# Second layer norm: row statistics rebuilt from accumulator outputs and spread over VectorE, ScalarE and GpSimd

A Trainium2 kernel in raw Bass, reviewed for correctness before it was run.

## The reference

~~~python
import numpy as np
import jax
import jax.numpy as jnp
def _softmax(x, axis=-1):
    return jax.nn.softmax(x, axis=axis)
def _gelu(x):
    return jax.nn.gelu(x, approximate=True)
def _silu(x):
    return jax.nn.silu(x)
def _sigmoid(x):
    return jax.nn.sigmoid(x)
def _layernorm(x, axis=-1, eps=1e-05):
    m = jnp.mean(x, axis=axis, keepdims=True)
    v = jnp.var(x, axis=axis, keepdims=True)
    return (x - m) / jnp.sqrt(v + eps)
def _scatter_add(tgt, idx, src, axis=0):
    return tgt.at[idx].add(src)
def _segment_sum(src, seg, n):
    return jax.ops.segment_sum(src, seg, n)
kernel_name = 'mk_seq_postln_d1_jaxref_r2_a62a91'
def setup_inputs(seed: int=0):
    np.random.seed(seed)
    _w = jnp.asarray
    def _L0_attn_setup():
        import jax, jax.numpy as jnp
        import numpy as np
        B, L, H, P = (4, 2048, 512, 128)
        def _bin_op(ei, ej):
            A_i, Bu_i = ei
            A_j, Bu_j = ej
            return (A_j * A_i, A_j * Bu_i + Bu_j)
        def _s5(x, log_real, imag, B_real, B_imag, C_real, C_imag, D, log_Delta):
            Lam = jax.lax.complex(-jnp.exp(log_real), imag)
            B_tilde = jax.lax.complex(B_real, B_imag)
            C_tilde = jax.lax.complex(C_real, C_imag)
            Delta = jnp.exp(log_Delta)
            Lambda_bar = jnp.exp(Lam * Delta)
            Lam_safe = jnp.where(jnp.abs(Lam) < 1e-06, jnp.full_like(Lam, 1e-06), Lam)
            B_bar = ((Lambda_bar - 1.0) / Lam_safe)[:, None] * B_tilde
            Bu = x.astype(jnp.complex64) @ B_bar.T
            La = jnp.broadcast_to(Lambda_bar[None, None, :], Bu.shape)
            _, xs = jax.lax.associative_scan(_bin_op, (La, Bu), axis=1)
            ys = jnp.real(xs @ C_tilde.T) + D * x
            return jax.nn.gelu(ys, approximate=False)
        key = jax.random.key(seed)
        ks = jax.random.split(key, 17)
        std_b = 1.0 / H ** 0.5
        std_c = 1.0 / P ** 0.5
        d = {'x': jax.random.normal(ks[0], (B, L, H), dtype=jnp.float32)}
        for i, pfx in enumerate(['fwd', 'bwd']):
            o = 1 + 8 * i
            d[pfx + '_log_real'] = jax.random.normal(ks[o], (P,)) * 0.5
            d[pfx + '_imag'] = jax.random.normal(ks[o + 1], (P,))
            d[pfx + '_B_real'] = jax.random.normal(ks[o + 2], (P, H)) * std_b
            d[pfx + '_B_imag'] = jax.random.normal(ks[o + 3], (P, H)) * std_b
            d[pfx + '_C_real'] = jax.random.normal(ks[o + 4], (H, P)) * std_c
            d[pfx + '_C_imag'] = jax.random.normal(ks[o + 5], (H, P)) * std_c
            d[pfx + '_D'] = jnp.ones((H,), dtype=jnp.float32)
            d[pfx + '_log_Delta'] = jnp.zeros((P,), dtype=jnp.float32)
        return d
    _L0_attn_in = _L0_attn_setup()
    def _L0_ffn_setup():
        import jax, jax.numpy as jnp
        import numpy as np
        EPS = 1e-05
        @jax.custom_vjp
        def ste_quantize(w):
            scale = jnp.maximum(jnp.mean(jnp.abs(w)), EPS)
            return jnp.clip(jnp.round(w / scale), -1.0, 1.0)
        def _ste_fwd(w):
            return (ste_quantize(w), None)
        def _ste_bwd(_, g):
            return (g,)
        ste_quantize.defvjp(_ste_fwd, _ste_bwd)
        key = jax.random.key(seed)
        k1, k2 = jax.random.split(key)
        x = jax.random.normal(k1, (8, 4096, 512), dtype=jnp.float32)
        weight = jax.random.normal(k2, (512, 512), dtype=jnp.float32) * 0.02
        return {'x': x, 'weight': weight}
    _L0_ffn_in = _L0_ffn_setup()
    _d = {'L0_attn_x': _L0_attn_in['x'], 'L0_attn_fwd_log_real': _L0_attn_in['fwd_log_real'], 'L0_attn_fwd_imag': _L0_attn_in['fwd_imag'], 'L0_attn_fwd_B_real': _L0_attn_in['fwd_B_real'], 'L0_attn_fwd_B_imag': _L0_attn_in['fwd_B_imag'], 'L0_attn_fwd_C_real': _L0_attn_in['fwd_C_real'], 'L0_attn_fwd_C_imag': _L0_attn_in['fwd_C_imag'], 'L0_attn_fwd_D': _L0_attn_in['fwd_D'], 'L0_attn_fwd_log_Delta': _L0_attn_in['fwd_log_Delta'], 'L0_attn_bwd_log_real': _L0_attn_in['bwd_log_real'], 'L0_attn_bwd_imag': _L0_attn_in['bwd_imag'], 'L0_attn_bwd_B_real': _L0_attn_in['bwd_B_real'], 'L0_attn_bwd_B_imag': _L0_attn_in['bwd_B_imag'], 'L0_attn_bwd_C_real': _L0_attn_in['bwd_C_real'], 'L0_attn_bwd_C_imag': _L0_attn_in['bwd_C_imag'], 'L0_attn_bwd_D': _L0_attn_in['bwd_D'], 'L0_attn_bwd_log_Delta': _L0_attn_in['bwd_log_Delta'], 'L0_ffn_weight': _L0_ffn_in['weight']}
    _x0 = _d['L0_attn_x']
    _d['L0_attn_x'] = jax.random.normal(jax.random.fold_in(jax.random.key(seed), 1), (4, 2048, 512), dtype=_x0.dtype)
    del _x0
    return _d
def reference(L0_attn_x, L0_attn_fwd_log_real, L0_attn_fwd_imag, L0_attn_fwd_B_real, L0_attn_fwd_B_imag, L0_attn_fwd_C_real, L0_attn_fwd_C_imag, L0_attn_fwd_D, L0_attn_fwd_log_Delta, L0_attn_bwd_log_real, L0_attn_bwd_imag, L0_attn_bwd_B_real, L0_attn_bwd_B_imag, L0_attn_bwd_C_real, L0_attn_bwd_C_imag, L0_attn_bwd_D, L0_attn_bwd_log_Delta, L0_ffn_weight):
    def _L0_attn_ref(x, fwd_log_real, fwd_imag, fwd_B_real, fwd_B_imag, fwd_C_real, fwd_C_imag, fwd_D, fwd_log_Delta, bwd_log_real, bwd_imag, bwd_B_real, bwd_B_imag, bwd_C_real, bwd_C_imag, bwd_D, bwd_log_Delta):
        import jax, jax.numpy as jnp
        import numpy as np
        B, L, H, P = (4, 2048, 512, 128)
        def _bin_op(ei, ej):
            A_i, Bu_i = ei
            A_j, Bu_j = ej
            return (A_j * A_i, A_j * Bu_i + Bu_j)
        def _s5(x, log_real, imag, B_real, B_imag, C_real, C_imag, D, log_Delta):
            Lam = jax.lax.complex(-jnp.exp(log_real), imag)
            B_tilde = jax.lax.complex(B_real, B_imag)
            C_tilde = jax.lax.complex(C_real, C_imag)
            Delta = jnp.exp(log_Delta)
            Lambda_bar = jnp.exp(Lam * Delta)
            Lam_safe = jnp.where(jnp.abs(Lam) < 1e-06, jnp.full_like(Lam, 1e-06), Lam)
            B_bar = ((Lambda_bar - 1.0) / Lam_safe)[:, None] * B_tilde
            Bu = x.astype(jnp.complex64) @ B_bar.T
            La = jnp.broadcast_to(Lambda_bar[None, None, :], Bu.shape)
            _, xs = jax.lax.associative_scan(_bin_op, (La, Bu), axis=1)
            ys = jnp.real(xs @ C_tilde.T) + D * x
            return jax.nn.gelu(ys, approximate=False)
        y_f = _s5(x, fwd_log_real, fwd_imag, fwd_B_real, fwd_B_imag, fwd_C_real, fwd_C_imag, fwd_D, fwd_log_Delta)
        x_flip = jnp.flip(x, axis=1)
        y_b = _s5(x_flip, bwd_log_real, bwd_imag, bwd_B_real, bwd_B_imag, bwd_C_real, bwd_C_imag, bwd_D, bwd_log_Delta)
        return y_f + jnp.flip(y_b, axis=1)
    def _L0_ffn_ref(x, weight):
        import jax, jax.numpy as jnp
        import numpy as np
        EPS = 1e-05
        @jax.custom_vjp
        def ste_quantize(w):
            scale = jnp.maximum(jnp.mean(jnp.abs(w)), EPS)
            return jnp.clip(jnp.round(w / scale), -1.0, 1.0)
        def _ste_fwd(w):
            return (ste_quantize(w), None)
        def _ste_bwd(_, g):
            return (g,)
        ste_quantize.defvjp(_ste_fwd, _ste_bwd)
        w_ternary = ste_quantize(weight)
        scale = jnp.maximum(jnp.mean(jnp.abs(weight)), EPS)
        return jnp.einsum('bsi,oi->bso', x, w_ternary * scale)
    x = L0_attn_x
    x = _layernorm(x + _L0_attn_ref(x, L0_attn_fwd_log_real, L0_attn_fwd_imag, L0_attn_fwd_B_real, L0_attn_fwd_B_imag, L0_attn_fwd_C_real, L0_attn_fwd_C_imag, L0_attn_fwd_D, L0_attn_fwd_log_Delta, L0_attn_bwd_log_real, L0_attn_bwd_imag, L0_attn_bwd_B_real, L0_attn_bwd_B_imag, L0_attn_bwd_C_real, L0_attn_bwd_C_imag, L0_attn_bwd_D, L0_attn_bwd_log_Delta), axis=-1)
    x = _layernorm(x + _L0_ffn_ref(x, L0_ffn_weight), axis=-1)
    return x
_drawn_inputs = setup_inputs
def setup_inputs(seed=0):
    import zlib
    import numpy as np
    out = dict(_drawn_inputs(seed))
    spreads = {'L0_attn_fwd_D': (1.0, 0.2),
     'L0_attn_fwd_log_Delta': (0.0, 0.1),
     'L0_attn_bwd_D': (1.0, 0.2),
     'L0_attn_bwd_log_Delta': (0.0, 0.1)}
    factors = {}
    for name, (base, spread) in spreads.items():
        noise = np.random.default_rng([zlib.crc32(name.encode()), seed]).standard_normal(out[name].shape)
        drawn = base * np.exp(spread * noise) if base else spread * noise
        out[name] = jnp.asarray(drawn.astype(out[name].dtype))
    for name, factor in factors.items():
        out[name] = (out[name] * factor).astype(out[name].dtype)
    return out
~~~

## The kernel before

This version passed the check below.

Parts that the change does not touch are left out, as marked.

~~~python
import concourse.bass as bass
from concourse import mybir
from contextlib import ExitStack
import numpy as np
P = 128
NB, L, H = 4, 2048, 512
T = 512
NK = L // T
HB = H // P
TB = T // P
EPS = 1e-5
LAM_MIN = 1e-6
MAGIC = 12582912.0
TWO_PI = 2 * np.pi
PI_1 = float(np.float32(6.28125))
PI_2 = float(np.float32(TWO_PI - PI_1))
PI_3 = float(np.float32(TWO_PI - PI_1 - PI_2))
PI_DOWN = float(np.nextafter(np.float32(np.pi), np.float32(0)))
F_, B_ = 0, 1
def build(nc, x_d, bt_d, ct_d, wt_d, d_d, par_d, out_d):
    f32, f32r = mybir.dt.float32, mybir.dt.float32r
    ALU = mybir.AluOpType
    ACT = mybir.ActivationFunctionType
    AX = mybir.AxisListType.X
    ctx = ExitStack()
    with ctx:
        def sb(name, shape, dt=f32):
            return ctx.enter_context(nc.sbuf_tensor(name, [P] + shape, dt))
        def sem(name):
            return ctx.enter_context(nc.semaphore(name))
        x_a = sb("x_a", [HB, T])
        x_hi = sb("x_hi", [2, HB, T], f32r)
        x_lo = sb("x_lo", [2, HB, T], f32r)
        x_b = sb("x_b", [HB, T])
        bt_hi = sb("bt_hi", [HB, 4, P], f32r)
        bt_lo = sb("bt_lo", [HB, 4, P], f32r)
        ct = sb("ct", [4, H])
        wc = sb("wc", [HB, H], f32r)
        d_sb = sb("d_sb", [2, HB])
        tab_in = sb("tab_in", [2, 2, T])
        tab_out = sb("tab_out", [2, 2, T])
        v_f = sb("v_f", [NK, 2, T])
        st_b = sb("st_b", [NK, 2, T])
        v_b = sb("v_b", [2, T])
        z = sb("z", [2, T])
        st_f = sb("st_f", [2, T])
        prod = sb("prod", [2, 2, T])
        y = sb("y", [2 * HB, T])
        s = sb("s", [HB, T])
        s_hi = sb("s_hi", [HB, T], f32r)
        s_lo = sb("s_lo", [HB, T], f32r)
        s_t = sb("s_t", [2, H])
        w = sb("w", [TB, H])
        sums = sb("sums", [2, TB])
        stats = sb("stats", [TB, 6])
        mean_sum = sb("mean_sum", [TB])
        mean_gap = sb("mean_gap", [TB])
        sq_sum = sb("sq_sum", [TB])
        gap_sq = sb("gap_sq", [TB])
        mean_sq = sb("mean_sq", [TB])
        var_e = sb("var_e", [TB])
        neg_mean = sb("neg_mean", [TB])
        rstd = sb("rstd", [TB])
        shift = sb("shift", [TB])
        ident = sb("ident", [P])
        ones = sb("ones", [P])
        small = sb("small", [64])
        minus_half = sb("minus_half", [TB])
        rho = sb("rho", [2])
        scale = sb("scale", [1])
        pu = ctx.enter_context(nc.psum_tensor("pu", [P, 2, 2, T], f32))
        py = ctx.enter_context(nc.psum_tensor("py", [P, 4, T], f32))
        bt_loaded, ct_loaded, wt_loaded, par_loaded = map(sem, (
            "bt_loaded", "ct_loaded", "wt_loaded", "par_loaded"))
        consts_ready, ident_ready = sem("consts_ready"), sem("ident_ready")
        bt_hi_ready, bt_lo_ready = sem("bt_hi_ready"), sem("bt_lo_ready")
        ct_ready = sem("ct_ready")
        exps_ready, decay_ready, theta_ready = sem("exps_ready"), sem("decay_ready"), sem("theta_ready")
        first_sincos, modulus_ready, inverse_ready = map(sem, ("first_sincos", "modulus_ready", "inverse_ready"))
        gain_ready, table_products = sem("gain_ready"), sem("table_products")
        exponent_ready = sem("exponent_ready")
        phase_ready, sincos_ready = sem("phase_ready"), sem("sincos_ready")
        abs_sums, mean_abs, thresholds = sem("abs_sums"), sem("mean_abs"), sem("thresholds")
        ternary_ready, row_means, wc_ready = sem("ternary_ready"), sem("row_means"), sem("wc_ready")
        means_copied = sem("means_copied")
        setup_step, pool_step = sem("setup_step"), sem("pool_step")
        xa_loaded = sem("xa_loaded")
        x_hi_ready, x_lo_ready = sem("x_hi_ready"), sem("x_lo_ready")
        u_done = sem("u_done")
        in_products = sem("in_products")
        zb_ready, outb_products = sem("zb_ready"), sem("outb_products")
        rotated = sem("rotated")
        xb_loaded = sem("xb_loaded")
        zf_ready, outf_products = sem("zf_ready"), sem("outf_products")
        y_done, y_read = sem("y_done"), sem("y_read")
        gelu_ready, s_added = sem("gelu_ready"), sem("s_added")
        s_hi_ready, s_lo_ready = sem("s_hi_ready"), sem("s_lo_ready")
        t_done, t_copied, t_squared = sem("t_done"), sem("t_copied"), sem("t_squared")
        ff_done, w_ready = sem("ff_done"), sem("w_ready")
        stats_ready = sem("stats_ready")
        halves_read, gap_squared, sq_ready = sem("halves_read"), sem("gap_squared"), sem("sq_ready")
        var_ready, rstd_ready, shift_ready = sem("var_ready"), sem("rstd_ready"), sem("shift_ready")
        eps_var = sem("eps_var")
        final_ready, stored = sem("final_ready"), sem("stored")
        def first(b):
            return isinstance(b, int) and b == 0
        def last(b):
            return isinstance(b, int) and b == NB
        def chunk_a(b, k):
            return NK * b + k
        def chunk_b(b, k):
            return NK * (b - 1) + k
        def ahead(b, k):
            return last(b) and 0 < k < NK
        def outputs(b, k):
            here = range(HB if ahead(b, k) else 0, 2 * HB)
            return here, range(HB if ahead(b, k + 1) else 0)
        def following(b, k):
            return (b, k + 1) if k < NK - 1 else (b + 1, 0)
        def slot(b, pos):
            return pos + (b % 2) * (NK - 1 - 2 * pos)
        def rotations(b, k):
            if first(b):
                return 3 * k - 1 if k else 0
            begun = 3 * NK + 1 + 4 * NK * (b - 1)
            if last(b):
                return begun + k
            return begun + (4 * k - 1 if k else 0)
        def out_f_done(b, k):
            return rotations(b, k) + (3 if k == NK - 1 else 1 if last(b) or k == 0 else 2)
        def start(eng, *sems):
            for x in sems:
                eng.sem_inc(x, 16 if x is stored else 1)
        def steps(eng, step):
            for k in range(NK):
                step(0, k)
            with eng.Fori(1, NB) as b:
# ... lines 138 to 144 left out
        phase = y[:, HB:2 * HB, :].rearrange("p (d c) t -> p d c t", d=2)
        means = s_t[:, 0, :]
        th_hi = sb("th_hi", [2], f32r)
        lam_re, is_small, keep, lam_im = small[:, 22:24], small[:, 24:26], small[:, 26:28], small[:, 28:30]
# ... lines 149 to 179 left out
        def _(pe):
# ... lines 181 to 206 left out
            def y_products(b, k, directions=(F_, B_)):
                n = chunk_b(b, k)
                for d in directions:
# ... lines 210 to 215 left out
                    for h in range(HB):
                        if d == B_ and ahead(b, k):
                            acc = pu[:, h // 2, h % 2, :]
                        else:
                            acc = py[:, h, :]
                            if d == F_ and h < 2:
                                pe.wait_ge(w_ready, 1 + TB * n - 1 + h)
                            elif d == F_:
                                pe.wait_ge(t_squared, 1 + TB * n - 3 + h)
                            else:
                                pe.wait_ge(y_read, 2 * HB * n + h + 1)
# ... lines 227 to 232 left out
            def feed_forward(b, k):
# ... lines 234 to 238 left out
                def transpose(t):
                    if t >= 2:
                        pe.wait_ge(t_squared, 1 + TB * n + t - 1)
                    for h in range(HB):
                        mm = nc.tensor.transpose(py[:, 2 + t % 2, P * h:P * h + P], s[:, h, P * t:P * t + P],
                                                 ident[:, :])
                    mm.then_inc(t_done, 1)
                def high(t):
                    if t >= 2:
                        pe.wait_ge(w_ready, 1 + TB * n + t - 1)
                    for h in range(HB):
                        nc.tensor.matmul(py[:, t % 2, :], s_hi[:, h, P * t:P * t + P], wc[:, h, :],
# ... lines 251 to 305 left out
        def _(act):
            start(act, t_squared, stored)
            act.wait_ge(theta_ready, 1)
            nc.scalar.activation(small[:, 60:62], small[:, 56:58], ACT.Sin)
            nc.scalar.activation(small[:, 58:60], small[:, 62:64], ACT.Sin, scale=-1.0).then_inc(first_sincos, 1)
            act.wait_ge(bt_loaded, 16)
            nc.scalar.activation(bt_hi[:, :, :, :], bt_raw, ACT.Copy).then_inc(bt_hi_ready, 1)
            def tables_setup():
                for d in (F_, B_):
                    act.wait_ge(phase_ready, d + 1)
                    nc.scalar.activation(tab_out[:, d, 1, :], phase[:, d, 0, :], ACT.Sin)
                    nc.scalar.activation(tab_out[:, d, 0, :], phase[:, d, 1, :], ACT.Sin, scale=-1.0)\
                      .then_inc(sincos_ready, 1)
                    if d == F_:
                        act.wait_ge(gain_ready, 1)
                    act.wait_ge(sincos_ready, d + 1)
                    nc.scalar.activation(phase[:, d, 0, :], tab_out[:, d, 1, :], ACT.Identity, scale=gain[:, 2 + d:3 + d])
                    nc.scalar.activation(phase[:, d, 1, :], tab_out[:, d, 1, :], ACT.Identity, scale=gain[:, d:d + 1])\
                      .then_inc(table_products, 1)
            def weights_setup():
                act.wait_ge(wt_loaded, 16)
                nc.scalar.activation(ternary, wt_raw, ACT.Abs, accum_out=small[:, 40:41]).then_inc(abs_sums, 1)
                act.wait_ge(ct_loaded, 32)
                for c in (1, 3):
                    neg = nc.scalar.activation(ct[:, c, :], ct[:, c, :], ACT.Copy, scale=-1.0)
                neg.then_inc(ct_ready, 1)
            def x_high(b, k):
                if not (first(b) and k < 2):
                    act.wait_ge(u_done, 2 * (chunk_a(b, k) - 1))
                act.wait_ge(xa_loaded, 16 * (chunk_a(b, k) + 1))
                for h in range(HB):
                    nc.scalar.activation(x_hi[:, k % 2, h, :], x_a[:, h, :], ACT.Copy).then_inc(x_hi_ready, 1)
            def final(b, k):
                n = chunk_b(b, k)
                act.wait_ge(shift_ready, n + 1)
                halves = 2 if last(b) and k == NK - 1 else 1
                rows = TB // halves
                for i in range(halves):
# ... lines 344 to 347 left out
                    fin.then_inc(final_ready, 1)
                    act.wait_ge(final_ready, n + 1 + i)
                    act.dma_start(out_d[bass.ds(n, 1), P * ts[0]:P * (ts[-1] + 1), :]
                                  .rearrange("o (t p) h -> p (o t) h", p=P), w[:, ts[0]:ts[-1] + 1, :])\
                       .then_inc(stored, 16)
            x_high(0, 0)
            def step(b, k):
                if first(b) and k == 0:
                    tables_setup()
                if not first(b):
                    n = chunk_b(b, k)
                    def s_high(h):
                        act.wait_ge(s_added, 1 + 2 * HB * n + HB + h + 1)
                        nc.scalar.activation(s_hi[:, h, :], s[:, h, :], ACT.Copy).then_inc(s_hi_ready, 1)
                    def gelu(n, j):
                        act.wait_ge(y_read, 2 * HB * n + j + 1)
                        nc.scalar.activation(y[:, j, :], y[:, j, :], ACT.Gelu).then_inc(gelu_ready, 1)
                    here, early = outputs(b, k)
                    for j in here:
                        if k and j == (6 if last(b) else 0 if k == NK - 1 else 2):
                            final(b, k - 1)
                        gelu(n, j)
                        if j >= HB + 2:
                            s_high(j - HB - 2)
                    s_high(HB - 2)
                    s_high(HB - 1)
                if not last(b):
                    x_high(*following(b, k))
                if first(b) and k == 0:
                    weights_setup()
                if first(b) and k == NK - 1:
                    act.wait_ge(row_means, 1)
                    nc.scalar.activation(means, py[:, 1, :], ACT.Copy).then_inc(means_copied, 1)
                if not first(b):
                    for t in range(TB):
                        act.wait_ge(t_done, TB * n + t + 1)
                        act.wait_ge(w_ready, 1 + TB * n + max(t - 1, 0))
                        bank = py[:, 2 + t % 2, :]
                        nc.scalar.activation(s_t[:, t % 2, :], bank, ACT.Copy,
                                             accum_out=sums[:, 0, t:t + 1]).then_inc(t_copied, 1)
                        act.wait_ge(t_copied, TB * n + t + 1)
                        nc.scalar.activation(bank, bank, ACT.Square,
                                             accum_out=sums[:, 1, t:t + 1]).then_inc(t_squared, 1)
                    for j in early:
                        gelu(n + 1, j)
                    if k == NK - 1:
                        final(b, k)
            steps(act, step)
        @block.gpsimd
        def _(pool):
            start(pool, s_added)
            count = [0]
            def link(ins):
                count[0] += 1
                ins.then_inc(pool_step, 1)
                pool.wait_ge(pool_step, count[0])
            nc.gpsimd.memset(minus_half[:, :], -0.5)
            link(nc.gpsimd.memset(small[:, 44:48], float(np.e)))
            pool.wait_ge(par_loaded, 16)
            nc.gpsimd.tensor_tensor(small[:, 8:12], small[:, 44:48], small[:, 0:4], ALU.pow).then_inc(exps_ready, 1)
            nc.gpsimd.memset(ones[:, :], 1.0 / H).then_inc(consts_ready, 1)
            nc.gpsimd.memset(ident[:, :], 0.0).then_inc(ident_ready, 1)
            pool.wait_ge(ident_ready, 1)
            nc.gpsimd.affine_select(out=ident[:, :], in_=ident[:, :], compare_op=ALU.not_equal, fill=1.0,
                                    base=0, pattern=[[-1, P]], channel_multiplier=1).then_inc(ident_ready, 1)
            def tt(out, a, b_, op):
                link(nc.gpsimd.tensor_tensor(out, a, b_, op))
            def ts(out, a, s1, s2, op1, op2=None):
                link(nc.gpsimd.tensor_scalar(out, a, s1, s2, op1, op2) if op2 else
                     nc.gpsimd.tensor_scalar(out, a, s1, s2, op1))
            def modulus_setup():
                pool.wait_ge(exps_ready, 1)
                tt(lam_re, small[:, 8:10], small[:, 8:10], ALU.mult)
                tt(is_small, small[:, 4:6], small[:, 4:6], ALU.mult)
                tt(is_small, is_small, lam_re, ALU.add)
                ts(is_small, is_small, LAM_MIN ** 2, None, ALU.is_lt)
                ts(keep, is_small, -1.0, 1.0, ALU.mult, ALU.add)
                ts(is_small, is_small, LAM_MIN, None, ALU.mult)
                tt(lam_re, small[:, 8:10], keep, ALU.mult)
                tt(lam_re, is_small, lam_re, ALU.subtract)
                tt(lam_im, small[:, 4:6], keep, ALU.mult)
                tt(modulus, lam_re, lam_re, ALU.mult)
                tt(temp, lam_im, lam_im, ALU.mult)
                nc.gpsimd.tensor_tensor(modulus, modulus, temp, ALU.add).then_inc(modulus_ready, 1)
            def gain_setup():
                pool.wait_ge(first_sincos, 1)
                pool.wait_ge(decay_ready, 1)
                tt(lr, small[:, 58:60], rho[:, :], ALU.mult)
                tt(li, small[:, 60:62], rho[:, :], ALU.mult)
                ts(lr, lr, -1.0, None, ALU.add)
                tt(gain[:, 0:2], lr, lam_re, ALU.mult)
                tt(temp, li, lam_im, ALU.mult)
                tt(gain[:, 0:2], gain[:, 0:2], temp, ALU.add)
                tt(gain[:, 2:4], li, lam_re, ALU.mult)
                tt(temp, lr, lam_im, ALU.mult)
                tt(gain[:, 2:4], gain[:, 2:4], temp, ALU.subtract)
                pool.wait_ge(inverse_ready, 1)
                nc.gpsimd.tensor_tensor(gain[:, 0:2], gain[:, 0:2], modulus, ALU.mult)
                nc.gpsimd.tensor_tensor(gain[:, 2:4], gain[:, 2:4], modulus, ALU.mult).then_inc(gain_ready, 1)
            modulus_setup()
            pool.wait_ge(exponent_ready, 1)
            nc.gpsimd.tensor_tensor(rho[:, :], small[:, 44:46], small[:, 12:14], ALU.pow).then_inc(decay_ready, 1)
            def weights_low(d):
                pool.wait_ge(bt_hi_ready, 1)
                c = slice(2 * d, 2 * d + 2)
                nc.gpsimd.tensor_tensor(bt_lo[:, :, c, :], bt_raw[:, :, c, :], bt_hi[:, :, c, :].bitcast(f32),
                                        ALU.subtract).then_inc(bt_lo_ready, 1)
            def ternary_setup():
                pool.wait_ge(thresholds, 1)
                link(nc.gpsimd.tensor_scalar(ternary, wt_raw, small[:, 41:42], None, ALU.is_gt))
            def ternary_end():
                link(nc.gpsimd.tensor_scalar(wt_raw, wt_raw, small[:, 42:43], None, ALU.is_lt))
                nc.gpsimd.tensor_tensor(ternary, ternary, wt_raw, ALU.subtract).then_inc(ternary_ready, 1)
            def centre_setup():
                pool.wait_ge(means_copied, 1)
                for h in range(HB):
                    nc.gpsimd.tensor_tensor(wc[:, h, :], ternary[:, h, :], means, ALU.subtract)\
                      .then_inc(wc_ready, 1)
            def x_low(b, k):
                for h in range(HB):
                    pool.wait_ge(x_hi_ready, HB * chunk_a(b, k) + h + 1)
                    nc.gpsimd.tensor_tensor(x_lo[:, k % 2, h, :], x_a[:, h, :], x_hi[:, k % 2, h, :].bitcast(f32),
                                            ALU.subtract)\
                      .then_inc(x_lo_ready, 1)
            def norm_factors(b, k):
                n = chunk_b(b, k)
                pool.wait_ge(var_ready, n + 1)
                nc.gpsimd.tensor_tensor(rstd[:, :], var_e[:, :], minus_half[:, :], ALU.pow).then_inc(rstd_ready, 1)
                pool.wait_ge(rstd_ready, n + 1)
                nc.gpsimd.tensor_tensor(shift[:, :], neg_mean[:, :], rstd[:, :], ALU.mult).then_inc(shift_ready, 1)
            weights_low(F_)
            gain_setup()
            x_low(0, 0)
            weights_low(B_)
            def step(b, k):
                if not first(b):
                    here, early = outputs(b, k)
                    if k and not last(b):
                        norm_factors(b, k - 1)
                    n = chunk_b(b, k)
                    def s_low(h):
                        pool.wait_ge(s_hi_ready, HB * n + h + 1)
                        nc.gpsimd.tensor_tensor(s_lo[:, h, :], s[:, h, :], s_hi[:, h, :].bitcast(f32),
                                                ALU.subtract).then_inc(s_lo_ready, 1)
                    def add(n, j):
                        h = j % HB
                        if j == 0:
                            pool.wait_ge(xb_loaded, 16 * (n + 1))
                            pool.wait_ge(ff_done, 1 + TB * n)
                        pool.wait_ge(gelu_ready, 2 * HB * n + j + 1)
                        if j >= HB:
                            pool.wait_ge(s_added, 1 + 2 * HB * n + h + 1)
                        nc.gpsimd.tensor_tensor(s[:, h, :], (x_b if j < HB else s)[:, h, :], y[:, j, :],
                                                ALU.add).then_inc(s_added, 1)
                    for j in here:
                        add(n, j)
                    for h in range(HB):
                        s_low(h)
                if first(b) and k == NK - 1:
                    centre_setup()
                if not last(b):
# ... lines 509 to 513 left out
                if not first(b):
                    for j in early:
                        add(n + 1, j)
                    if k == NK - 1 or last(b):
                        norm_factors(b, k)
            steps(pool, step)
        @block.vector
        def _(dve):
            start(dve, w_ready)
            count = [0]
            def link(ins):
# ... lines 525 to 527 left out
            V = nc.vector
            def tables_setup():
                jv = z
                link(V.memset(st_f[:, 0, :], 1.0))
                link(V.tensor_tensor_scan(jv[:, 0, :], st_f[:, 0, :], st_f[:, 0, :], 0.0, ALU.mult, ALU.add))
                link(V.tensor_copy(jv[:, 1, ::-1], jv[:, 0, :]))
                dve.wait_ge(exps_ready, 1)
# ... lines 535 to 539 left out
                turns, th_lo = small[:, 16:18], small[:, 20:22]
                link(V.tensor_scalar(turns, theta, 1 / TWO_PI, MAGIC, ALU.mult, ALU.add))
                link(V.tensor_scalar(turns, turns, MAGIC, None, ALU.subtract))
                for part in (PI_1, PI_2, PI_3):
                    link(V.scalar_tensor_tensor(out=theta, in0=turns, scalar=-part, in1=theta,
                                                op0=ALU.mult, op1=ALU.add))
                first_sin, first_cos = small[:, 56:58], small[:, 62:64]
                link(V.tensor_scalar(first_sin, theta, PI_DOWN, -PI_DOWN, ALU.min, ALU.max))
                link(V.scalar_tensor_tensor(out=first_cos, in0=first_sin, scalar=-1.0, in1=first_sin,
                                            op0=ALU.mult, op1=ALU.max))
                V.tensor_scalar(first_cos, first_cos, float(np.pi / 2), None, ALU.subtract).then_inc(theta_ready, 1)
                link(V.tensor_copy(th_hi[:, :], theta))
                link(V.tensor_tensor(th_lo, theta, th_hi[:, :].bitcast(f32), ALU.subtract))
                for d in (F_, B_):
                    ph, q = phase[:, d, 0, :], phase[:, d, 1, :]
                    link(V.tensor_scalar(ph, jv[:, d, :], th_hi[:, d:d + 1].bitcast(f32), None, ALU.mult))
                    link(V.tensor_scalar(q, jv[:, d, :], theta[:, d:d + 1], 1 / TWO_PI, ALU.mult, ALU.mult))
                    link(V.tensor_scalar(q, q, MAGIC, MAGIC, ALU.add, ALU.subtract))
                    link(V.scalar_tensor_tensor(out=ph, in0=q, scalar=-PI_1, in1=ph, op0=ALU.mult, op1=ALU.add))
                    link(V.scalar_tensor_tensor(out=ph, in0=q, scalar=-PI_2, in1=ph, op0=ALU.mult, op1=ALU.add))
                    link(V.scalar_tensor_tensor(out=ph, in0=jv[:, d, :], scalar=th_lo[:, d:d + 1], in1=ph,
                                                op0=ALU.mult, op1=ALU.add))
                    link(V.tensor_scalar(ph, ph, PI_DOWN, -PI_DOWN, ALU.min, ALU.max))
                    link(V.scalar_tensor_tensor(out=q, in0=ph, scalar=-1.0, in1=ph, op0=ALU.mult, op1=ALU.max))
                    V.tensor_scalar(q, q, float(np.pi / 2), None, ALU.subtract).then_inc(phase_ready, 1)
                    if d == F_:
                        dve.wait_ge(modulus_ready, 1)
                        V.reciprocal(modulus, modulus).then_inc(inverse_ready, 1)
            def tab_in_setup(d):
# ... lines 569 to 572 left out
                V.scalar_tensor_tensor(out=tab_in[:, d, 0, :], in0=cos, scalar=gain[:, d:d + 1],
                                       in1=phase[:, d, 0, :], op0=ALU.mult, op1=ALU.add)
                link(V.scalar_tensor_tensor(out=tab_in[:, d, 1, :], in0=cos, scalar=gain[:, 2 + d:3 + d],
                                            in1=phase[:, d, 1, :], op0=ALU.mult, op1=ALU.subtract))
            def ternary_setup():
                dve.wait_ge(mean_abs, 1)
                link(V.tensor_scalar(scale[:, :], py[:, 0, 0:1], 1.0 / H, EPS, ALU.mult, ALU.max))
                link(V.tensor_scalar(small[:, 41:42], scale[:, :], 0.5, None, ALU.mult))
                V.tensor_scalar(small[:, 42:43], scale[:, :], -0.5, None, ALU.mult).then_inc(thresholds, 1)
            def wide(table):
                return table.to_broadcast([P, 2, T])
            def rotate_in(b, k, d, done):
                n = 2 * chunk_a(b, k) + d
                dve.wait_ge(rotated, done)
                dve.wait_ge(u_done, n + 1)
                V.tensor_tensor(prod[:, 0, :, :], pu[:, d, :, :], wide(tab_in[:, d, 0:1, :]), ALU.mult)
# ... lines 589 to 595 left out
                else:
                    re, im = v_b[:, 0, :], v_b[:, 1, :]
                V.tensor_tensor(re, prod[:, 0, 0, :], pu[:, d, 1, :], ALU.subtract)
                V.tensor_tensor(im, prod[:, 0, 1, :], pu[:, d, 0, :], ALU.add).then_inc(rotated, 1)
            def rotate_out(n, d, re, im, z_ready, products):
                dve.wait_ge(z_ready, n + 1)
# ... lines 602 to 604 left out
                dve.wait_ge(products, n + 1)
                V.tensor_tensor(re, prod[:, 0, 0, :], prod[:, 1, 1, :], ALU.subtract)
                V.tensor_tensor(im, prod[:, 0, 1, :], prod[:, 1, 0, :], ALU.add).then_inc(rotated, 1)
            def scan_b(b, k, c, done):
                dve.wait_ge(rotated, done)
                if k == 0:
                    init = 0.0
                else:
                    init = st_b[:, bass.ds(slot(b, NK - k), 1), c, 0:1].rearrange("p o t -> p (o t)")
                op = V.tensor_tensor_scan(z[:, c, ::-1], rho[:, B_:B_ + 1].to_broadcast([P, T]), v_b[:, c, ::-1],
                                          init, ALU.mult, ALU.add)
                if c:
                    op.then_inc(zb_ready, 1)
            def out_b(b, k):
                sl = bass.ds(slot(b, NK - 1 - k), 1)
                re, im = (st_b[:, sl, c, :].rearrange("p o t -> p (o t)") for c in range(2))
                if not first(b):
                    dve.wait_ge(y_done, 1 + 2 * HB * (chunk_b(b, k) + 1))
                rotate_out(chunk_a(b, k), B_, re, im, zb_ready, outb_products)
            def scan_f(b, k, c, done):
                dve.wait_ge(rotated, done)
                if k == 0:
                    init = 0.0
                else:
                    init = st_f[:, c, T - 1:T]
                sl = bass.ds(slot(b - 1, k), 1)
                op = V.tensor_tensor_scan(z[:, c, :], rho[:, F_:F_ + 1].to_broadcast([P, T]),
                                          v_f[:, sl, c, :].rearrange("p o t -> p (o t)"), init, ALU.mult, ALU.add)
                if c:
                    op.then_inc(zf_ready, 1)
            def out_f(b, k):
                n = chunk_b(b, k)
                rotate_out(n, F_, st_f[:, 0, :], st_f[:, 1, :], zf_ready, outf_products)
            def read_y(b, k, j):
                n = chunk_b(b, k)
                half, h = divmod(j, HB)
                d = 1 - half if ahead(b, k) else half
                bank = pu[:, h // 2, h % 2, :] if ahead(b, k) and d == B_ else py[:, h, :]
                if j == 0:
                    dve.wait_ge(xb_loaded, 16 * (n + 1))
                if k:
                    dve.wait_ge(s_added, 1 + 2 * HB * n - (2 * HB - 1 - j))
                elif j == 0:
                    dve.wait_ge(s_added, 1 + 2 * HB * n)
                dve.wait_ge(y_done, 1 + 2 * HB * n + j + 1)
                V.scalar_tensor_tensor(out=y[:, j, :], in0=x_b[:, h, :], scalar=d_sb[:, d, h:h + 1],
                                       in1=bank, op0=ALU.mult, op1=ALU.add).then_inc(y_read, 1)
            def norm(b, k, between=()):
                n = chunk_b(b, k)
                between = list(between)
                dve.wait_ge(stored, 16 + 16 * n)
                for t in range(TB):
                    dve.wait_ge(t_copied, TB * n + t + 1)
                    dve.wait_ge(ff_done, 1 + TB * n + t + 1)
                    V.scalar_tensor_tensor(out=w[:, t, :], in0=py[:, t % 2, :], scalar=scale[:, 0:1],
                                           in1=s_t[:, t % 2, :], op0=ALU.mult, op1=ALU.add).then_inc(w_ready, 1)
                    if t == TB - 1:
                        while between:
                            between.pop(0)()
                    dve.wait_ge(w_ready, 1 + TB * n + t + 1)
                    V.bn_stats(stats[:, t, :], w[:, t, :]).then_inc(stats_ready, 1)
                    if between and t < 2:
                        between.pop(0)()
                dve.wait_ge(stats_ready, TB * (n + 1))
                dve.wait_ge(t_squared, 1 + TB * (n + 1))
                V.tensor_tensor(mean_gap[:, :], stats[:, :, 1], stats[:, :, 4], ALU.subtract)
                V.tensor_tensor(mean_sum[:, :], stats[:, :, 1], stats[:, :, 4], ALU.add).then_inc(halves_read, 1)
                V.tensor_tensor(sq_sum[:, :], stats[:, :, 2], stats[:, :, 5], ALU.add)
                V.scalar_tensor_tensor(out=mean_sq[:, :], in0=sums[:, 0, :], scalar=-1 / H, in1=sums[:, 0, :],
                                       op0=ALU.mult, op1=ALU.mult)
                dve.wait_ge(halves_read, n + 1)
                V.scalar_tensor_tensor(out=gap_sq[:, :], in0=mean_gap[:, :], scalar=H / 4, in1=mean_gap[:, :],
                                       op0=ALU.mult, op1=ALU.mult).then_inc(gap_squared, 1)
                V.tensor_scalar(neg_mean[:, :], mean_sum[:, :], -0.5, None, ALU.mult)
                dve.wait_ge(gap_squared, n + 1)
                V.tensor_tensor(gap_sq[:, :], gap_sq[:, :], sq_sum[:, :], ALU.add)
                V.tensor_tensor(mean_sq[:, :], mean_sq[:, :], sums[:, 1, :], ALU.add).then_inc(sq_ready, 1)
                dve.wait_ge(sq_ready, n + 1)
                V.scalar_tensor_tensor(out=var_e[:, :], in0=mean_sq[:, :], scalar=EPS, in1=gap_sq[:, :],
                                       op0=ALU.mult, op1=ALU.add).then_inc(eps_var, 1)
                dve.wait_ge(eps_var, n + 1)
                V.tensor_scalar(var_e[:, :], var_e[:, :], 1 / H, EPS * EPS, ALU.mult, ALU.add).then_inc(var_ready, 1)
            def step(b, k):
                fill = []
                done = rotations(b, k)
                def backward(b, k, done):
                    return [lambda: scan_b(b, k, 0, done), lambda: scan_b(b, k, 1, done), lambda: out_b(b, k)]
                if k and not last(b):
                    fill = backward(b, k - 1, done)
                if not first(b):
                    if not last(b) and k == NK - 1:
                        while fill:
                            fill.pop(0)()
                        fill = [lambda: rotate_in(b, k, F_, out_f_done(b, k) - 2)]
                    here, early = outputs(b, k)
                    for j in here:
                        read_y(b, k, j)
                        if fill:
                            fill.pop(0)()
                while fill:
                    fill.pop(0)()
                def next_forward():
                    nb, nk = (b, k + 1) if k < NK - 1 else (b + 1, 0)
                    before = out_f_done(b, k) - 1
                    scan_f(nb, nk, 0, before)
                    scan_f(nb, nk, 1, before)
                    out_f(nb, nk)
                if not first(b) and k < NK - 1:
                    next_forward()
                if not last(b):
                    if k < NK - 1:
                        done = done + (k > 0) if first(b) else out_f_done(b, k)
                        rotate_in(b, k, F_, done)
                        if first(b) and k == 0:
                            tab_in_setup(B_)
                        rotate_in(b, k, B_, done + 1)
                        if first(b) and k == 0:
                            ternary_setup()
# ... lines 723 to 738 left out
def kernel(**inputs):
# ... lines 740 to 756 left out
    args = [nc.dram_tensor(f"{n}_dram", v.shape, _mybir.dt.from_np(v.dtype), kind="ExternalInput").ap()
            for n, v in arrays.items()]
    out = nc.dram_tensor("out_dram", (NB * NK, T, H), _mybir.dt.float32, kind="ExternalOutput").ap()
# ... lines 760 to 763 left out
~~~

## The change

The change takes the statistics of the second layer norm off VectorE, which ran `bn_stats` plus a chain of small operations per chunk. VectorE now gets the row sum of `w` as an accumulator output of the operation that forms `w`, and turns it into `neg_mean`. ScalarE squares `w + neg_mean` with a summed output, up to two tiles behind its transposed-bank work. GpSimd combines that sum with the first norm's sums into `var_e`, just before the power and shift it already computed.

~~~diff
--- before.py
+++ after.py
@@ -51,16 +51,14 @@
         s_lo = sb("s_lo", [HB, T], f32r)
         s_t = sb("s_t", [2, H])
         w = sb("w", [TB, H])
         sums = sb("sums", [2, TB])
-        stats = sb("stats", [TB, 6])
-        mean_sum = sb("mean_sum", [TB])
-        mean_gap = sb("mean_gap", [TB])
-        sq_sum = sb("sq_sum", [TB])
-        gap_sq = sb("gap_sq", [TB])
-        mean_sq = sb("mean_sq", [TB])
+        squares = sb("squares", [H])
+        w_sum = sb("w_sum", [TB])
+        w_sq = sb("w_sq", [TB])
+        neg_mean = sb("neg_mean", [TB])
         var_e = sb("var_e", [TB])
-        neg_mean = sb("neg_mean", [TB])
+        sq_e = sb("sq_e", [TB])
         rstd = sb("rstd", [TB])
         shift = sb("shift", [TB])
         ident = sb("ident", [P])
         ones = sb("ones", [P])
@@ -96,12 +94,11 @@
         gelu_ready, s_added = sem("gelu_ready"), sem("s_added")
         s_hi_ready, s_lo_ready = sem("s_hi_ready"), sem("s_lo_ready")
         t_done, t_copied, t_squared = sem("t_done"), sem("t_copied"), sem("t_squared")
         ff_done, w_ready = sem("ff_done"), sem("w_ready")
-        stats_ready = sem("stats_ready")
-        halves_read, gap_squared, sq_ready = sem("halves_read"), sem("gap_squared"), sem("sq_ready")
-        var_ready, rstd_ready, shift_ready = sem("var_ready"), sem("rstd_ready"), sem("shift_ready")
-        eps_var = sem("eps_var")
+        mean_ready, w_squared = sem("mean_ready"), sem("w_squared")
+        norm_step, var_ready = sem("norm_step"), sem("var_ready")
+        rstd_ready, shift_ready = sem("rstd_ready"), sem("shift_ready")
         final_ready, stored = sem("final_ready"), sem("stored")
         def first(b):
             return isinstance(b, int) and b == 0
         def last(b):
@@ -378,8 +375,12 @@
                 if first(b) and k == NK - 1:
                     act.wait_ge(row_means, 1)
                     nc.scalar.activation(means, py[:, 1, :], ACT.Copy).then_inc(means_copied, 1)
                 if not first(b):
+                    def square_w(t):
+                        act.wait_ge(mean_ready, TB * n + t + 1)
+                        nc.scalar.activation(squares[:, :], w[:, t, :], ACT.Square, bias=neg_mean[:, t:t + 1],
+                                             accum_out=w_sq[:, t:t + 1]).then_inc(w_squared, 1)
                     for t in range(TB):
                         act.wait_ge(t_done, TB * n + t + 1)
                         act.wait_ge(w_ready, 1 + TB * n + max(t - 1, 0))
                         bank = py[:, 2 + t % 2, :]
@@ -387,8 +388,12 @@
                                              accum_out=sums[:, 0, t:t + 1]).then_inc(t_copied, 1)
                         act.wait_ge(t_copied, TB * n + t + 1)
                         nc.scalar.activation(bank, bank, ACT.Square,
                                              accum_out=sums[:, 1, t:t + 1]).then_inc(t_squared, 1)
+                        if t >= 2:
+                            square_w(t - 2)
+                    square_w(TB - 2)
+                    square_w(TB - 1)
                     for j in early:
                         gelu(n + 1, j)
                     if k == NK - 1:
                         final(b, k)
@@ -470,8 +475,22 @@
                                             ALU.subtract)\
                       .then_inc(x_lo_ready, 1)
             def norm_factors(b, k):
                 n = chunk_b(b, k)
+                done = 4 * n
+                pool.wait_ge(t_squared, 1 + TB * (n + 1))
+                nc.gpsimd.tensor_tensor(var_e[:, :], sums[:, 0, :], sums[:, 0, :], ALU.mult)
+                nc.gpsimd.tensor_scalar(sq_e[:, :], sums[:, 1, :], EPS, None, ALU.mult).then_inc(norm_step, 1)
+                pool.wait_ge(norm_step, done + 1)
+                nc.gpsimd.tensor_scalar(var_e[:, :], var_e[:, :], -EPS / H, None, ALU.mult).then_inc(norm_step, 1)
+                pool.wait_ge(norm_step, done + 2)
+                nc.gpsimd.tensor_tensor(sq_e[:, :], sq_e[:, :], var_e[:, :], ALU.add).then_inc(norm_step, 1)
+                pool.wait_ge(norm_step, done + 3)
+                pool.wait_ge(w_squared, TB * (n + 1))
+                nc.gpsimd.tensor_tensor(var_e[:, :], sq_e[:, :], w_sq[:, :], ALU.add).then_inc(norm_step, 1)
+                pool.wait_ge(norm_step, done + 4)
+                nc.gpsimd.tensor_scalar(var_e[:, :], var_e[:, :], 1 / H, EPS * EPS, ALU.mult, ALU.add)\
+                  .then_inc(var_ready, 1)
                 pool.wait_ge(var_ready, n + 1)
                 nc.gpsimd.tensor_tensor(rstd[:, :], var_e[:, :], minus_half[:, :], ALU.pow).then_inc(rstd_ready, 1)
                 pool.wait_ge(rstd_ready, n + 1)
                 nc.gpsimd.tensor_tensor(shift[:, :], neg_mean[:, :], rstd[:, :], ALU.mult).then_inc(shift_ready, 1)
@@ -651,40 +670,26 @@
                                        in1=bank, op0=ALU.mult, op1=ALU.add).then_inc(y_read, 1)
             def norm(b, k, between=()):
                 n = chunk_b(b, k)
                 between = list(between)
+                def mean(t):
+                    dve.wait_ge(w_ready, 1 + TB * n + t + 1)
+                    V.tensor_scalar(neg_mean[:, t:t + 1], w_sum[:, t:t + 1], -1 / H, None, ALU.mult)\
+                     .then_inc(mean_ready, 1)
                 dve.wait_ge(stored, 16 + 16 * n)
                 for t in range(TB):
                     dve.wait_ge(t_copied, TB * n + t + 1)
                     dve.wait_ge(ff_done, 1 + TB * n + t + 1)
                     V.scalar_tensor_tensor(out=w[:, t, :], in0=py[:, t % 2, :], scalar=scale[:, 0:1],
-                                           in1=s_t[:, t % 2, :], op0=ALU.mult, op1=ALU.add).then_inc(w_ready, 1)
-                    if t == TB - 1:
-                        while between:
-                            between.pop(0)()
-                    dve.wait_ge(w_ready, 1 + TB * n + t + 1)
-                    V.bn_stats(stats[:, t, :], w[:, t, :]).then_inc(stats_ready, 1)
+                                           in1=s_t[:, t % 2, :], op0=ALU.mult, op1=ALU.add,
+                                           accum_out=w_sum[:, t:t + 1]).then_inc(w_ready, 1)
+                    if t:
+                        mean(t - 1)
                     if between and t < 2:
                         between.pop(0)()
-                dve.wait_ge(stats_ready, TB * (n + 1))
-                dve.wait_ge(t_squared, 1 + TB * (n + 1))
-                V.tensor_tensor(mean_gap[:, :], stats[:, :, 1], stats[:, :, 4], ALU.subtract)
-                V.tensor_tensor(mean_sum[:, :], stats[:, :, 1], stats[:, :, 4], ALU.add).then_inc(halves_read, 1)
-                V.tensor_tensor(sq_sum[:, :], stats[:, :, 2], stats[:, :, 5], ALU.add)
-                V.scalar_tensor_tensor(out=mean_sq[:, :], in0=sums[:, 0, :], scalar=-1 / H, in1=sums[:, 0, :],
-                                       op0=ALU.mult, op1=ALU.mult)
-                dve.wait_ge(halves_read, n + 1)
-                V.scalar_tensor_tensor(out=gap_sq[:, :], in0=mean_gap[:, :], scalar=H / 4, in1=mean_gap[:, :],
-                                       op0=ALU.mult, op1=ALU.mult).then_inc(gap_squared, 1)
-                V.tensor_scalar(neg_mean[:, :], mean_sum[:, :], -0.5, None, ALU.mult)
-                dve.wait_ge(gap_squared, n + 1)
-                V.tensor_tensor(gap_sq[:, :], gap_sq[:, :], sq_sum[:, :], ALU.add)
-                V.tensor_tensor(mean_sq[:, :], mean_sq[:, :], sums[:, 1, :], ALU.add).then_inc(sq_ready, 1)
-                dve.wait_ge(sq_ready, n + 1)
-                V.scalar_tensor_tensor(out=var_e[:, :], in0=mean_sq[:, :], scalar=EPS, in1=gap_sq[:, :],
-                                       op0=ALU.mult, op1=ALU.add).then_inc(eps_var, 1)
-                dve.wait_ge(eps_var, n + 1)
-                V.tensor_scalar(var_e[:, :], var_e[:, :], 1 / H, EPS * EPS, ALU.mult, ALU.add).then_inc(var_ready, 1)
+                while between:
+                    between.pop(0)()
+                mean(TB - 1)
             def step(b, k):
                 fill = []
                 done = rotations(b, k)
                 def backward(b, k, done):
~~~

## The check

The check is the build for the chip, then a run in the instruction-level simulator with its race detector on. The run must end, and the outputs must be finite and agree with the reference within bounds. The ways it can end:

A. it passes
B. a data race: two accesses to the same memory (SBUF, PSUM or DRAM) that nothing orders, a PSUM bank conflict among them
C. a semaphore race: a wait that different increments can meet, or an increment or clear that is not ordered with a wait and can change what the wait sees
D. deadlock or hang: instructions wait on each other for ever, whether the build finds the cycle, the simulator stops, or the run times out
E. NaN or inf turns up in an output or on the way
F. wrong values: finite, but they differ from the reference by more than the check allows
G. a read of memory that was never written or still holds another tile's data, or an access out of bounds
H. the build refuses the kernel: no space, an operand or instruction that the hardware rules do not allow, or a check of the builder such as low-precision accumulation
I. the chip stops the program with an error

## The review, before the run

**Least trusted place: `squares`.** Every `square_w` writes the same `[P, H]` scratch, and nobody reads it.
- Calls 0 and 1 are separated by ScalarE's own `act.wait_ge(t_copied, TB * n + t + 1)` at t=3.
- Calls 1, 2 and 3 have only `mean_ready` waits between them. Those come from VectorE and do not imply that the previous square finished.
- What remains is a write after write on one strict-FIFO engine, where an increment also covers earlier instructions.
- The old kernel appears to rely on similar same-engine order. `rotate_in` reads `pu[:, d, :, :]` in an operation with no increment, and the later lines use `pu` as already multiplied.
- Against that, ScalarE does wait on `t_copied` before its in-place Square. A detector stricter about same-engine writes would object here.
- Across chunks the scratch is ordered through `w_squared`, GpSimd, `shift_ready` and `final`.

**`w_sum`, `neg_mean`.**
- `mean(t)` waits `w_ready >= 1 + TB*n + t + 1`. With the initial 1, that is exactly tile t's operation.
- `neg_mean` is read by ScalarE's square and by GpSimd's shift. Its next write follows `dve.wait_ge(stored, 16 + 16 * n)`, which means chunk n-1 is stored. That store follows `final`, `shift_ready` and all four squares.
- `w_sum` is safe by the same chain.

**`w`.** `square_w` reads it before `final` rewrites it, because `shift_ready` needs `w_squared >= TB*(n+1)`.

**`sums`, `w_sq`.** GpSimd now reads them. ScalarE overwrites `sums` in the next chunk's t loop. Before that loop it always runs `final` of the previous chunk: at j=2, at j=0 for the last k, at j=6 in the last block, or at the end of the previous step. `final` waits `shift_ready`, so the reads are finished.

**`var_e`, `sq_e`, `rstd`, `shift`.**
- The first two are now private to GpSimd. `norm_step` gets four increments per chunk and `done = 4 * n`; the waits run done+1 to done+4.
- The first `var_e` product has no increment, but the following `sq_e` increment covers it. `gain_setup` uses the same form on GpSimd.
- `rstd` and `shift` are written after `w_squared` of chunk n, which follows `final` of chunk n-1 in ScalarE's order.
- `norm_factors` runs once per chunk in ascending n, including twice in a step with k = NK-1.

**Counts.** `mean_ready` and `w_squared` get TB increments per chunk from zero. The waits `TB*n+t+1` and `TB*(n+1)` match. Each has a single incrementing engine.

**Deadlock.**
- At t=2 ScalarE waits for `mean(0)`, issued after `w(1)`. That needs `t_copied(1)`, already done, and `ff_done(1)`.
- At t=3 it waits for `mean(1)`, which follows `w(2)`. That needs `high(2)`, which waits only for `w(0)`.
- `mean(3)` follows the `between` work: scans, rotations and output products. From the visible code these need PE products and earlier adds, not ScalarE's later gelus or `final`.
- GpSimd's early adds in the last block precede `norm_factors`, and ScalarE's early gelus follow the squares. No cycle appears.

**Dropped VectorE wait on `t_squared`.** VectorE reads banks 2 and 3 of `py` only after `y_done`. PE itself waits `t_squared` before refilling those banks, so the bank order survives.

**Space.** The listed large tensors total about 200 KiB per partition, and small tensors add under 2 KiB. `squares` adds 2 KiB, which stays below the roughly 208 KiB that the Trainium skill's SBUF page gives as usable. The omitted aliases make this slightly uncertain.

**Operands and numerics.**
- The `scalar_tensor_tensor` has one PSUM input and one SBUF input. Its `accum_out` is new on VectorE in this file; the summing meaning is expected but not shown.
- ScalarE's `accum_out` already works here into never-initialised `sums`.
- The variance is `(w_sq + EPS*(sums1 - sums0²/H))/H + EPS²`, algebraically what the old code had. `neg_mean = -w_sum/H` also agrees. The centred squares avoid cancellation.

Chances: A 70%, B 15%, C 2%, D 3%, E 1%, F 3%, G 1%, H 4%, I 1%.

Forecast: A

## The result

The version failed with a data race.

~~~text
RaceCondition: Single-core race (core 0)
WRITE(squares) without proper synchronization with prior op WRITE(squares) which is Activation instruction #61, but this WRITE is only synchronized with Activation instructions through #59.
Prior Instruction I-1728 : ACT Activation wait:S[mean_ready]>=R[Activation_tmp_1704] out=[dt.float32@squares_set:[[512, 128], [1, 512]], dt.float32@w_sq_set+1:[[4, 128], [1, 1]]] in=[dt.float32@w_set+512:[[2048, 128], [1, 512]], dt.float32@neg_mean_set+1:[[4, 128], [1, 1]], 1, 0] func=ActivationFunctionType.Square  update:S[w_squared]++1
Current Instruction I-1730 : ACT Activation wait:S[mean_ready]>=R[Activation_tmp_1711] out=[dt.float32@squares_set:[[512, 128], [1, 512]], dt.float32@w_sq_set+2:[[4, 128], [1, 1]]] in=[dt.float32@w_set+1024:[[2048, 128], [1, 512]], dt.float32@neg_mean_set+2:[[4, 128], [1, 1]], 1, 0] func=ActivationFunctionType.Square  update:S[w_squared]++1
~~~

## The repair

A later version passed the same check. Against the failing version:

~~~diff
--- before.py
+++ after.py
@@ -58,18 +58,20 @@
         neg_mean = sb("neg_mean", [TB])
         var_e = sb("var_e", [TB])
         sq_e = sb("sq_e", [TB])
         rstd = sb("rstd", [TB])
         shift = sb("shift", [TB])
         ident = sb("ident", [P])
         ones = sb("ones", [P])
         small = sb("small", [64])
         minus_half = sb("minus_half", [TB])
+        eps, minus_eps_over_h = sb("eps", [TB]), sb("minus_eps_over_h", [TB])
+        h_eps_sq, one_over_h = sb("h_eps_sq", [TB]), sb("one_over_h", [TB])
         rho = sb("rho", [2])
         scale = sb("scale", [1])
         pu = ctx.enter_context(nc.psum_tensor("pu", [P, 2, 2, T], f32))
         py = ctx.enter_context(nc.psum_tensor("py", [P, 4, T], f32))
         bt_loaded, ct_loaded, wt_loaded, par_loaded = map(sem, (
             "bt_loaded", "ct_loaded", "wt_loaded", "par_loaded"))
         consts_ready, ident_ready = sem("consts_ready"), sem("ident_ready")
         bt_hi_ready, bt_lo_ready = sem("bt_hi_ready"), sem("bt_lo_ready")
         ct_ready = sem("ct_ready")
@@ -90,19 +92,19 @@
         rotated = sem("rotated")
         xb_loaded = sem("xb_loaded")
         zf_ready, outf_products = sem("zf_ready"), sem("outf_products")
         y_done, y_read = sem("y_done"), sem("y_read")
         gelu_ready, s_added = sem("gelu_ready"), sem("s_added")
         s_hi_ready, s_lo_ready = sem("s_hi_ready"), sem("s_lo_ready")
         t_done, t_copied, t_squared = sem("t_done"), sem("t_copied"), sem("t_squared")
         ff_done, w_ready = sem("ff_done"), sem("w_ready")
         mean_ready, w_squared = sem("mean_ready"), sem("w_squared")
-        norm_step, var_ready = sem("norm_step"), sem("var_ready")
+        norm_step = sem("norm_step")
         rstd_ready, shift_ready = sem("rstd_ready"), sem("shift_ready")
         final_ready, stored = sem("final_ready"), sem("stored")
         def first(b):
             return isinstance(b, int) and b == 0
         def last(b):
             return isinstance(b, int) and b == NB
         def chunk_a(b, k):
             return NK * b + k
         def chunk_b(b, k):
@@ -371,18 +373,20 @@
                 if not last(b):
                     x_high(*following(b, k))
                 if first(b) and k == 0:
                     weights_setup()
                 if first(b) and k == NK - 1:
                     act.wait_ge(row_means, 1)
                     nc.scalar.activation(means, py[:, 1, :], ACT.Copy).then_inc(means_copied, 1)
                 if not first(b):
                     def square_w(t):
+                        if t:
+                            act.wait_ge(w_squared, TB * n + t)
                         act.wait_ge(mean_ready, TB * n + t + 1)
                         nc.scalar.activation(squares[:, :], w[:, t, :], ACT.Square, bias=neg_mean[:, t:t + 1],
                                              accum_out=w_sq[:, t:t + 1]).then_inc(w_squared, 1)
                     for t in range(TB):
                         act.wait_ge(t_done, TB * n + t + 1)
                         act.wait_ge(w_ready, 1 + TB * n + max(t - 1, 0))
                         bank = py[:, 2 + t % 2, :]
                         nc.scalar.activation(s_t[:, t % 2, :], bank, ACT.Copy,
                                              accum_out=sums[:, 0, t:t + 1]).then_inc(t_copied, 1)
@@ -400,19 +404,21 @@
             steps(act, step)
         @block.gpsimd
         def _(pool):
             start(pool, s_added)
             count = [0]
             def link(ins):
                 count[0] += 1
                 ins.then_inc(pool_step, 1)
                 pool.wait_ge(pool_step, count[0])
-            nc.gpsimd.memset(minus_half[:, :], -0.5)
+            for tile, value in ((minus_half, -0.5), (eps, EPS), (minus_eps_over_h, -EPS / H),
+                                (h_eps_sq, H * EPS * EPS), (one_over_h, 1 / H)):
+                nc.gpsimd.memset(tile[:, :], value)
             link(nc.gpsimd.memset(small[:, 44:48], float(np.e)))
             pool.wait_ge(par_loaded, 16)
             nc.gpsimd.tensor_tensor(small[:, 8:12], small[:, 44:48], small[:, 0:4], ALU.pow).then_inc(exps_ready, 1)
             nc.gpsimd.memset(ones[:, :], 1.0 / H).then_inc(consts_ready, 1)
             nc.gpsimd.memset(ident[:, :], 0.0).then_inc(ident_ready, 1)
             pool.wait_ge(ident_ready, 1)
             nc.gpsimd.affine_select(out=ident[:, :], in_=ident[:, :], compare_op=ALU.not_equal, fill=1.0,
                                     base=0, pattern=[[-1, P]], channel_multiplier=1).then_inc(ident_ready, 1)
             def tt(out, a, b_, op):
@@ -470,33 +476,34 @@
                       .then_inc(wc_ready, 1)
             def x_low(b, k):
                 for h in range(HB):
                     pool.wait_ge(x_hi_ready, HB * chunk_a(b, k) + h + 1)
                     nc.gpsimd.tensor_tensor(x_lo[:, k % 2, h, :], x_a[:, h, :], x_hi[:, k % 2, h, :].bitcast(f32),
                                             ALU.subtract)\
                       .then_inc(x_lo_ready, 1)
             def norm_factors(b, k):
                 n = chunk_b(b, k)
-                done = 4 * n
+                done = 5 * n
                 pool.wait_ge(t_squared, 1 + TB * (n + 1))
                 nc.gpsimd.tensor_tensor(var_e[:, :], sums[:, 0, :], sums[:, 0, :], ALU.mult)
-                nc.gpsimd.tensor_scalar(sq_e[:, :], sums[:, 1, :], EPS, None, ALU.mult).then_inc(norm_step, 1)
+                nc.gpsimd.tensor_tensor(sq_e[:, :], sums[:, 1, :], eps[:, :], ALU.mult).then_inc(norm_step, 1)
                 pool.wait_ge(norm_step, done + 1)
-                nc.gpsimd.tensor_scalar(var_e[:, :], var_e[:, :], -EPS / H, None, ALU.mult).then_inc(norm_step, 1)
+                nc.gpsimd.tensor_tensor(var_e[:, :], var_e[:, :], minus_eps_over_h[:, :], ALU.mult)
+                nc.gpsimd.tensor_tensor(sq_e[:, :], sq_e[:, :], h_eps_sq[:, :], ALU.add).then_inc(norm_step, 1)
                 pool.wait_ge(norm_step, done + 2)
                 nc.gpsimd.tensor_tensor(sq_e[:, :], sq_e[:, :], var_e[:, :], ALU.add).then_inc(norm_step, 1)
                 pool.wait_ge(norm_step, done + 3)
                 pool.wait_ge(w_squared, TB * (n + 1))
                 nc.gpsimd.tensor_tensor(var_e[:, :], sq_e[:, :], w_sq[:, :], ALU.add).then_inc(norm_step, 1)
                 pool.wait_ge(norm_step, done + 4)
-                nc.gpsimd.tensor_scalar(var_e[:, :], var_e[:, :], 1 / H, EPS * EPS, ALU.mult, ALU.add)\
-                  .then_inc(var_ready, 1)
-                pool.wait_ge(var_ready, n + 1)
+                nc.gpsimd.tensor_tensor(var_e[:, :], var_e[:, :], one_over_h[:, :], ALU.mult)\
+                  .then_inc(norm_step, 1)
+                pool.wait_ge(norm_step, done + 5)
                 nc.gpsimd.tensor_tensor(rstd[:, :], var_e[:, :], minus_half[:, :], ALU.pow).then_inc(rstd_ready, 1)
                 pool.wait_ge(rstd_ready, n + 1)
                 nc.gpsimd.tensor_tensor(shift[:, :], neg_mean[:, :], rstd[:, :], ALU.mult).then_inc(shift_ready, 1)
             weights_low(F_)
             gain_setup()
             x_low(0, 0)
             weights_low(B_)
             def step(b, k):
                 if not first(b):
~~~

## Which parts matter

Each of these was run through the same check:

- only the part of the repair at lines 67 to 67 (from `rho = sb("rho", [2])`) of the failing version: failed with a data race, as before
- only the part of the repair at lines 380 to 380 (from `act.wait_ge(mean_ready, TB * n + t + 1)`) of the failing version: passed the check

## Why

**The fault.** The change gives ScalarE one scratch tile, `squares = sb("squares", [H])`. Every call of `square_w` writes all of it:

`nc.scalar.activation(squares[:, :], w[:, t, :], ACT.Square, bias=neg_mean[:, t:t + 1],`

The only wait inside `square_w` is `act.wait_ge(mean_ready, TB * n + t + 1)`. That semaphore is incremented by VectorE. It says that the mean of tile t is ready, not that the previous square has finished writing `squares`.

**Which pair.** The message gives the columns. The prior write has `w_sq_set+1`, so it is `square_w(1)`. The current one has `w_sq_set+2`, so it is `square_w(2)`. ScalarE's code order from t=3 is:

1. the Copy into `s_t`, which increments `t_copied`;
2. `act.wait_ge(t_copied, TB * n + t + 1)`;
3. the in-place Square of the bank, which increments `t_squared`;
4. `square_w(1)`;
5. `square_w(2)`, then `square_w(3)`.

If the Copy at t=3 is #59, the bank Square is #60 and `square_w(1)` is #61. This fits "only synchronized with Activation instructions through #59".

Both routes to `square_w(2)` end at that Copy. One is ScalarE's own wait on `t_copied`. The other goes through VectorE: `mean(2)` is issued after the operation that forms tile 3, and that operation waits for `t_copied` of tile 3. Neither reaches #61. Nothing on ScalarE waits for `w_squared`, although each square increments it; only GpSimd does.

The pair `square_w(0)`, `square_w(1)` is ordered. The first is issued at t=2, and the `t_copied` wait at t=3 covers everything ScalarE issued up to the Copy.

**The repair.** Two lines remove the fault:

`if t:`
`act.wait_ge(w_squared, TB * n + t)`

`w_squared` gets one increment per square and TB per chunk, so the value `TB * n + t` is reached exactly when `square_w(t - 1)` of chunk n has completed. The wait therefore orders each write of `squares` after the one before it within the chunk. This is a real ordering of the two writes, not a way around the detector. For t=1 it repeats an order that already existed. For t=0, the `t_copied` waits at t=0 to 2 already cover the previous chunk's squares.

The run with only this part passed the check, so it is sufficient. The run with only the new constant tiles failed as before.

The remaining parts are the memsets, the `tensor_tensor` forms in `norm_factors`, the five `norm_step` increments and the removal of `var_ready`. They rework GpSimd's arithmetic: adding `H * EPS * EPS` before dividing by H gives the old `EPS * EPS`. They have nothing to do with this race, since the check passes without them.

**Not settled.** Whether `square_w(2)` and `square_w(3)` would also have been reported is not shown. The code gives no order for that pair either: the only semaphore that `square_w(2)` increments is `w_squared`, the next ScalarE instruction that increments anything is `square_w(3)` itself, and GpSimd waits for the full `TB * (n + 1)`, which already needs `square_w(3)`. The chunk number is not in the message.

## On a chip

Wrong output on a chip is unlikely, because no line reads `squares` and each call puts its sum in its own column of `w_sq`, so whichever write lands last does not matter. The Trainium skill's ScalarE page does say that back-to-back ACTIVATEs overlap by about 93 ns, so the two writes may not be strictly separated in time, but only the checker is shown to object. This rests on the code and that page; no chip run is shown.

## The review in hindsight

The review named the cause and chose another letter. It put `squares` first and wrote that "Calls 1, 2 and 3 have only `mean_ready` waits between them", which is the reported race for calls 1 and 2. It gave B 15% and forecast A.

The wrong step was the reason for letting it go: "What remains is a write after write on one strict-FIFO engine, where an increment also covers earlier instructions." No wait in front of `square_w(2)` depends on an increment made by `square_w(1)` or by a later ScalarE instruction, so that rule could not help.

The support, "The old kernel appears to rely on similar same-engine order", was not checked. Its example reads `pu` first, and any write to it lies in lines that are left out, so what is visible is not two writes.

The visible code pointed the other way. `rotate_in` waits `dve.wait_ge(rotated, done)`, a VectorE semaphore, before VectorE rewrites `prod`. GpSimd's `add` waits for its own `s_added` before rewriting `s`, and waits for `ident_ready` between its two writes of `ident`. ScalarE waits for its own `t_copied` before overwriting a bank it had only read, which the review itself listed as counter-evidence. A file that waits on its own engine in all these places gives little ground for trusting issue order at `squares`.

## What to carry to other kernels

When an instruction is issued only for its accumulator output, treat its main output as a live buffer: two writes to one scratch tile need a wait or an explicit drain between them in this check, even on one engine and even if nobody reads the tile. For each reuse, ask which semaphore or drain proves the previous write complete; in this check, a wait on another engine's progress counts only if that progress depends on an increment made by the write or by a later compute instruction of the writing engine, or on a drain of that engine after the write. Issue order on a strict-FIFO engine did not satisfy the race detector here, and one wait on the engine's own completion semaphore did.
